# A change to a kernel

A Trainium2 kernel in Tile. Each change is traced through the code before it is run; then its result is given, and at the end why.

## The inputs

From the reference program:

~~~python
kernel_name = 'mk_pixart_seq_d1_seqx_r2_67aa4b'
~~~

The reference program's inputs, by name, type and shape:

~~~text
x: float32 [16, 1024, 512]
ctx_1024: float32 [16, 64, 512]
cond_1024: float32 [16, 512]
L0_xcond_Wq: float32 [512, 512]
L0_xcond_bq: float32 [512]
L0_xcond_Wkv: float32 [512, 1024]
L0_xcond_bkv: float32 [1024]
L0_xcond_Wp: float32 [512, 512]
L0_xcond_bp: float32 [512]
L0_xcond_Wss_q: float32 [512, 1024]
L0_xcond_bss_q: float32 [1024]
L0_xcond_Wss_kv: float32 [512, 1024]
L0_xcond_bss_kv: float32 [1024]
~~~

## The kernel

This version passes the check below.

~~~python
import math
from contextlib import ExitStack
import concourse.bass as bass
import concourse.tile as tile
from concourse import mybir
from concourse._compat import with_exitstack
from concourse.masks import make_identity
F32 = mybir.dt.float32
AF = mybir.ActivationFunctionType
ALU = mybir.AluOpType
AX = mybir.AxisListType
PSUM = bass.MemoryType.PSUM
P = 128
EPS = 1e-5
@with_exitstack
def cross_attention_block(
    ctx: ExitStack,
    tc: tile.TileContext,
    x: bass.AP,
    context: bass.AP,
    cond: bass.AP,
    w_q: bass.AP,
    b_q: bass.AP,
    w_kv: bass.AP,
    b_kv: bass.AP,
    w_p: bass.AP,
    b_p: bass.AP,
    w_ss_q: bass.AP,
    b_ss_q: bass.AP,
    w_ss_kv: bass.AP,
    b_ss_kv: bass.AP,
    out: bass.AP,
):
    nc = tc.nc
    B, LQ, H = x.shape
    LKV = context.shape[1]
    NH = 16
    DH = H // NH
    NC = H // P
    HPC = P // DH
    TB = 512
    NT = TB // P
    BPB = LQ // TB
    NB = B * BPB
    NJ = TB // 32
    HK = LKV // 2
    SCALE = 1.0 / math.sqrt(DH)
    assert H == 512 and 2 * LKV == P and BPB == 2 and NC == 4 and HPC == 4 and B == 16
    const = ctx.enter_context(tc.tile_pool(name="const", bufs=1))
    xpool = ctx.enter_context(tc.tile_pool(name="xpool", bufs=5))
    hpool = ctx.enter_context(tc.tile_pool(name="hpool", bufs=1))
    qpool = ctx.enter_context(tc.tile_pool(name="qpool", bufs=2))
    big = ctx.enter_context(tc.tile_pool(name="big", bufs=4))
    rpool = ctx.enter_context(tc.tile_pool(name="rpool", bufs=1))
    opool = ctx.enter_context(tc.tile_pool(name="opool", bufs=1))
    obpool = ctx.enter_context(tc.tile_pool(name="obpool", bufs=3))
    kvpool = ctx.enter_context(tc.tile_pool(name="kvpool", bufs=1))
    small = ctx.enter_context(tc.tile_pool(name="small", bufs=3))
    ps_s = ctx.enter_context(tc.tile_pool(name="ps_s", bufs=2, space=PSUM))
    ps_m = ctx.enter_context(tc.tile_pool(name="ps_m", bufs=4, space=PSUM))
    ctx.enter_context(tc.manual_schedule())
    def bank(name):
        return ps_m.tile([P, TB], F32, tag="mm", name=name)
    c_sb = const.tile([B, H], F32, name="c_sb")
    nc.sync.dma_start(c_sb, cond)
    NBR = 6 * NC
    brow = const.tile([NBR, P], F32, name="brow")
    at = 0
    for src, n in ((b_ss_q, 2 * NC), (b_ss_kv, 2 * NC), (b_q, NC), (b_kv[0:H], NC)):
        nc.sync.dma_start(brow[at : at + n, :], src.rearrange("(r f) -> r f", f=P))
        at += n
    ctx_tiles, x_tiles = {}, {}
    def load_context(b):
        t = kvpool.tile([P, H], F32, tag="ctx", name=f"ctx_{b}")
        nc.sync.dma_start(t, context[b : b + 2].rearrange("b k h -> (b k) h"))
        ctx_tiles[b] = t
    def load_x(i):
        b, s = divmod(i, BPB)
        t = xpool.tile([P, NT, H], F32, tag="x", name=f"x_{i}")
        nc.sync.dma_start(t, x[b, s * TB : (s + 1) * TB, :].rearrange("(t p) h -> p t h", p=P))
        x_tiles[i] = t
    load_context(0)
    w_ss = {}
    for name, w, eng in (("kv", w_ss_kv, nc.scalar), ("q", w_ss_q, nc.sync)):
        for j in range(2):
            t = big.tile([P, NC, H], F32, tag="big", name=f"wss_{name}_{j}")
            eng.dma_start(t, w[:, j * H : (j + 1) * H].rearrange("(c p) o -> p c o", p=P))
            w_ss[name, j] = t
    load_x(0)
    w_kv_sb = const.tile([P, NC, 2 * H], F32, name="w_kv_sb")
    nc.scalar.dma_start(w_kv_sb, w_kv.rearrange("(c p) o -> p c o", p=P))
    w_q_sb = const.tile([P, NC, H], F32, name="w_q_sb")
    nc.sync.dma_start(w_q_sb, w_q.rearrange("(c p) o -> p c o", p=P))
    load_x(1)
    b_v_sb = const.tile([P, P], F32, name="b_v_sb")
    for c in range(NC):
        nc.scalar.dma_start(
            b_v_sb[c * 32 : (c + 1) * 32, :],
            b_kv[H + c * P : H + (c + 1) * P].rearrange("(o h) -> o h", o=1).to_broadcast([32, P]),
        )
    b_p_sb = const.tile([P, H], F32, name="b_p_sb")
    nc.scalar.dma_start(b_p_sb, b_p.rearrange("(o h) -> o h", o=1).to_broadcast([P, H]))
    w_p_sb = const.tile([P, NC, H], F32, name="w_p_sb")
    nc.scalar.dma_start(w_p_sb, w_p.rearrange("(c p) o -> p c o", p=P))
    load_x(2)
    ident = const.tile([P, P], F32, name="ident")
    make_identity(nc, ident)
    eps_sb = const.tile([P, 1], F32, name="eps_sb")
    nc.vector.memset(eps_sb, EPS)
    pb = bank("pb")
    nc.tensor.transpose(pb[:, :NBR], brow, ident[:NBR, :NBR])
    bias_t = const.tile([P, NBR], F32, name="bias_t")
    nc.vector.tensor_copy(bias_t, pb[:, :NBR])
    bq_t = bias_t[:, 4 * NC : 5 * NC]
    bk_t = bias_t[:, 5 * NC : 6 * NC]
    silu = const.tile([B, H], F32, name="silu")
    nc.scalar.activation(silu, c_sb, AF.Exp, scale=-1.0)
    nc.vector.tensor_scalar_add(silu, silu, 1.0)
    nc.vector.reciprocal(silu, silu)
    nc.vector.tensor_mul(silu, silu, c_sb)
    pc = bank("pc")
    for c in range(NC):
        nc.tensor.transpose(
            pc[:, c * B : (c + 1) * B], silu[:, c * P : (c + 1) * P], ident[:B, :B]
        )
    silu_t = const.tile([P, NC, B], F32, name="silu_t")
    nc.vector.tensor_copy(silu_t.rearrange("p c b -> p (c b)"), pc[:, : NC * B])
    ss = {}
    def scale_shift(name, off):
        W = 2 * P
        pss = bank(f"pss_{name}")
        for c in range(NC):
            for p in range(4):
                nc.tensor.matmul(
                    pss[32 * p : 32 * p + B, :W],
                    lhsT=silu_t[:, c, :],
                    rhs=w_ss[name, p // 2][:, c, (p % 2) * W : (p % 2 + 1) * W],
                    start=(c == 0),
                    stop=(c == NC - 1),
                )
        rows = const.tile([P, W], F32, name=f"ssr_{name}")
        nc.vector.memset(rows, 0.0)
        for p in range(4):
            nc.vector.tensor_copy(rows[32 * p : 32 * p + B, :], pss[32 * p : 32 * p + B, :W])
        pst = bank(f"pst_{name}")
        for s in range(2):
            nc.tensor.transpose(pst[:, s * P : (s + 1) * P], rows[:, s * P : (s + 1) * P], ident)
        t = const.tile([P, 2 * NC, B], F32, name=f"ss_{name}")
        nc.vector.tensor_tensor(
            t.rearrange("f (p s) b -> f s p b", s=2),
            pst[:, : 2 * P].rearrange("f (s p b) -> f s p b", s=2, p=4)[:, :, :, :B],
            bias_t[:, off : off + 2 * NC]
            .rearrange("f (p s) -> f s p", s=2)
            .unsqueeze(3)
            .to_broadcast([P, 2, 4, B]),
            ALU.add,
        )
        nc.vector.tensor_scalar_add(t[:, :NC, :], t[:, :NC, :], 1.0)
        ss[name] = t
    def stats_rows(rows, tag):
        mv = small.tile([P, len(rows), 2], F32, tag=f"mv{tag}", name=f"mv{tag}")
        for j, r in enumerate(rows):
            bs = small.tile([P, 6], F32, tag="bs", name="bs")
            nc.vector.bn_stats(bs, r)
            nc.vector.bn_aggr(mv[:, j, :], bs)
        return mv
    def rstd_of(mv, n, tag):
        rstd = small.tile([P, 2, n], F32, tag=f"rstd{tag}", name=f"rstd{tag}")
        nc.scalar.activation(rstd[:, 0, :], mv[:, :, 1], AF.Sqrt, bias=eps_sb)
        nc.vector.reciprocal(rstd[:, 0, :], rstd[:, 0, :])
        nc.gpsimd.tensor_tensor(rstd[:, 1, :], mv[:, :, 0], rstd[:, 0, :], ALU.mult)
        nc.gpsimd.tensor_scalar(rstd[:, 1, :], rstd[:, 1, :], -1.0, None, ALU.mult)
        return rstd
    q_mv, kv_mv, q_rstd, kv_rstd = {}, {}, {}, {}
    def q_stats(i):
        q_mv[i] = stats_rows([x_tiles[i][:, t, :] for t in range(NT)], "q")
    def q_scale(i):
        q_rstd[i] = rstd_of(q_mv.pop(i), NT, "q")
    def kv_stats(b):
        kv_mv[b] = stats_rows([ctx_tiles[b]], "k")
    def kv_scale(b):
        kv_rstd[b] = rstd_of(kv_mv.pop(b), 1, "k")
    def normalise(dst, src, rstd, j):
        nc.scalar.activation(
            dst, src, AF.Identity, bias=rstd[:, 1, j : j + 1], scale=rstd[:, 0, j : j + 1]
        )
    h_tiles = {}
    def hidden(i):
        h = hpool.tile([P, NT, H], F32, tag="h", name=f"h_{i}")
        h_tiles[i] = h
    def hidden_rows(i, ts):
        for t in ts:
            normalise(h_tiles[i][:, t, :], x_tiles[i][:, t, :], q_rstd[i], t)
    def residual(i):
        for t in range(NT):
            nc.gpsimd.tensor_add(x_tiles[i][:, t, :], x_tiles[i][:, t, :], b_p_sb)
    k_tiles, v_tiles, xk_tiles, hk_tiles = {}, {}, {}, {}
    def context_hidden(b):
        hk = kvpool.tile([P, H], F32, tag="hk", name=f"hk_{b}")
        normalise(hk, ctx_tiles.pop(b), kv_rstd.pop(b), 0)
        hk_tiles[b] = hk
    def context_features(b):
        hk = hk_tiles.pop(b)
        pt = bank(f"pkt_{b}")
        for c in range(NC):
            nc.tensor.transpose(pt[:, c * P : (c + 1) * P], hk[:, c * P : (c + 1) * P], ident)
        xk = kvpool.tile([P, NC, P], F32, tag="xk", name=f"xk_{b}")
        sk = ss["kv"]
        for c in range(NC):
            for j in range(2):
                at = c * P + j * LKV
                nc.scalar.activation(
                    xk[:, c, j * LKV : (j + 1) * LKV],
                    pt[:, at : at + LKV],
                    AF.Identity,
                    scale=sk[:, c, b + j : b + j + 1],
                    bias=sk[:, NC + c, b + j : b + j + 1],
                )
        xk_tiles[b] = xk
    def keys(b):
        xk = xk_tiles[b]
        pk = bank(f"pk_{b}")
        for o in range(NC):
            for c in range(NC):
                nc.tensor.matmul(
                    pk[:, o * P : (o + 1) * P],
                    lhsT=w_kv_sb[:, c, o * P : (o + 1) * P],
                    rhs=xk[:, c, :],
                    start=(c == 0),
                    stop=(c == NC - 1),
                )
        kt = kvpool.tile([P, NC, P], F32, tag="kt", name=f"kt_{b}", bufs=2)
        nc.vector.tensor_tensor(
            kt,
            pk.rearrange("p (c k) -> p c k", c=NC),
            bk_t.unsqueeze(2).to_broadcast([P, NC, P]),
            ALU.add,
        )
        for j in range(2):
            k_tiles[b + j] = kt[:, :, j * LKV : (j + 1) * LKV]
    def values(b):
        xk = xk_tiles.pop(b)
        pv = bank(f"pv_{b}").rearrange("p (j z f) -> p j z f", j=2, z=2)
        for j in range(2):
            for z in range(2):
                at = j * LKV + z * HK
                for k in range(NC):
                    for c in range(NC):
                        nc.tensor.matmul(
                            pv[c * 32 : (c + 1) * 32, j, z, :],
                            lhsT=xk[:, k, at : at + HK],
                            rhs=w_kv_sb[:, k, H + c * P : H + (c + 1) * P],
                            start=(k == 0),
                            stop=(k == NC - 1),
                        )
        for j in range(2):
            vt = kvpool.tile([P, 2, P], F32, tag="vt", name=f"vt_{b + j}", bufs=4)
            nc.vector.tensor_tensor(
                vt, pv[:, j], b_v_sb.unsqueeze(1).to_broadcast([P, 2, P]), ALU.add
            )
            v_tiles[b + j] = vt
    xt_tiles, qt_tiles = {}, {}
    def features(i):
        b = i // BPB
        h = h_tiles.pop(i)
        sq = ss["q"]
        xt = qpool.tile([P, NC, TB], F32, tag="xt", name=f"xt_{i}", bufs=1)
        for c in range(NC):
            pt = bank(f"pxt_{i}_{c}")
            for t in range(NT):
                nc.tensor.transpose(
                    pt[:, t * P : (t + 1) * P], h[:, t, c * P : (c + 1) * P], ident
                )
            nc.scalar.activation(
                xt[:, c, :],
                pt,
                AF.Identity,
                bias=sq[:, NC + c, b : b + 1],
                scale=sq[:, c, b : b + 1],
            )
        xt_tiles[i] = xt
    def queries(i, o):
        xt = xt_tiles[i]
        if o == 0:
            qt_tiles[i] = qpool.tile([P, NC, TB], F32, tag="qt", name=f"qt_{i}")
        pq = bank(f"pq_{i}_{o}")
        for c in range(NC):
            nc.tensor.matmul(
                pq,
                lhsT=w_q_sb[:, c, o * P : (o + 1) * P],
                rhs=xt[:, c, :],
                start=(c == 0),
                stop=(c == NC - 1),
            )
        nc.scalar.activation(qt_tiles[i][:, o, :], pq, AF.Identity, bias=bq_t[:, o : o + 1])
    s_tiles, m_tiles = {}, {}
    def scores(i, z):
        kt, qt = k_tiles[i // BPB], qt_tiles[i]
        pss = [ps_s.tile([P, 2, TB], F32, tag="s", name=f"ps_{i}_{z}_{e}") for e in range(2)]
        for r in range(HPC):
            rows = slice(32 * r, 32 * r + 32)
            for c in range(NC):
                nc.tensor.matmul(
                    pss[r // 2][32 * c : 32 * c + 32, r % 2, :],
                    lhsT=kt[rows, c, z * HK : (z + 1) * HK],
                    rhs=qt[rows, c, :],
                    start=True,
                    stop=True,
                )
        if z == 0:
            m_tiles[i] = small.tile([P, 2, HPC, NJ], F32, tag="m2", name=f"m2_{i}")
        s_sb = big.tile([P, HPC, TB], F32, tag="big", name=f"s_{i}_{z}")
        for e in range(2):
            nc.vector.tensor_reduce(
                m_tiles[i][:, z, 2 * e : 2 * e + 2, :],
                pss[e].rearrange("p r (j a) -> p r j a", a=32),
                AX.X,
                ALU.max,
                apply_transpose=True,
            )
            nc.scalar.copy(s_sb[:, 2 * e : 2 * e + 2, :], pss[e])
        s_tiles[i, z] = s_sb
    def both(dst, src, op):
        nc.vector.tensor_reduce(dst, src.rearrange("p z r j -> p (r j) z"), AX.X, op)
    def spread(src, name):
        t = rpool.tile([P, HPC * TB], F32, tag="spread", name=name)
        nc.vector.transpose(t, src.unsqueeze(2).to_broadcast([P, HPC * NJ, 32]))
        return t.rearrange("p (r q) -> p r q", r=HPC)
    def shift(i):
        m = small.tile([P, HPC * NJ], F32, tag="m", name=f"m_{i}")
        both(m, m_tiles.pop(i), ALU.max)
        mb = spread(m, f"mb_{i}")
        for z in range(2):
            nc.gpsimd.tensor_tensor(s_tiles[i, z], s_tiles[i, z], mb, ALU.subtract)
    l_tiles = {}
    def weights(i, z):
        p = s_tiles[i, z]
        nc.scalar.activation(p, p, AF.Exp, scale=SCALE)
    def sums(i, z):
        if z == 0:
            l_tiles[i] = small.tile([P, 2, HPC, NJ], F32, tag="l2", name=f"l2_{i}")
        nc.vector.tensor_reduce(
            l_tiles[i][:, z],
            s_tiles[i, z].rearrange("p r (j a) -> p r j a", a=32),
            AX.X,
            ALU.add,
            apply_transpose=True,
        )
    def divide(i):
        v = small.tile([P, HPC * NJ], F32, tag="v", name=f"v_{i}")
        both(v, l_tiles.pop(i), ALU.add)
        nc.vector.reciprocal(v, v)
        vb = spread(v, f"vb_{i}")
        for z in range(2):
            nc.gpsimd.tensor_tensor(s_tiles[i, z], s_tiles[i, z], vb, ALU.mult)
    ot_tiles = {}
    def mix(i):
        vt = v_tiles[i // BPB]
        po = [ps_s.tile([P, 2, TB], F32, tag="s", name=f"po_{i}_{e}") for e in range(2)]
        for z in range(2):
            p = s_tiles.pop((i, z))
            for c in range(NC):
                rows = slice(32 * c, 32 * c + 32)
                for r in range(HPC):
                    nc.tensor.matmul(
                        po[c // 2][32 * r : 32 * r + 32, c % 2, :],
                        lhsT=vt[rows, z, 32 * r : 32 * r + 32],
                        rhs=p[rows, r, :],
                        start=(z == 0),
                        stop=(z == 1),
                    )
        ot = opool.tile([P, NC, TB], F32, tag="ot", name=f"ot_{i}")
        for e in range(2):
            nc.scalar.copy(ot[:, 2 * e : 2 * e + 2, :], po[e])
        ot_tiles[i] = ot
    def project(i, t):
        b, s = divmod(i, BPB)
        pp = bank(f"pp_{i}_{t}")
        for c in range(NC):
            nc.tensor.matmul(
                pp,
                lhsT=ot_tiles[i][:, c, t * P : (t + 1) * P],
                rhs=w_p_sb[:, c, :],
                start=(c == 0),
                stop=(c == NC - 1),
            )
        ob = obpool.tile([P, H], F32, tag="ob", name=f"ob_{i}_{t}")
        nc.vector.tensor_add(ob, pp, x_tiles[i][:, t, :])
        at_row = s * TB + t * P
        nc.sync.dma_start(out[b, at_row : at_row + P, :], ob)
        if t == NT - 1:
            x_tiles.pop(i)
    scale_shift("kv", 2 * NC)
    kv_stats(0)
    q_stats(0)
    kv_scale(0)
    q_scale(0)
    context_hidden(0)
    hidden(0)
    hidden_rows(0, range(NT))
    context_features(0)
    scale_shift("q", 0)
    features(0)
    q_stats(1)
    q_scale(1)
    keys(0)
    residual(0)
    for o in range(NC):
        queries(0, o)
    hidden(1)
    hidden_rows(1, range(NT))
    residual(1)
    features(1)
    values(0)
    q_stats(2)
    q_scale(2)
    for i in range(NB + 1):
        now, last, nxt, nxt2, nxt3 = i < NB, i > 0, i + 1 < NB, i + 2 < NB, i + 3 < NB
        kvb = i // 4 * 2 + 2
        kv = i % 4 if kvb < B else None
        if nxt3:
            load_x(i + 3)
        if kv == 0:
            load_context(kvb)
        if now:
            scores(i, 0)
        if nxt:
            queries(i + 1, 0)
        if now:
            scores(i, 1)
        if nxt:
            queries(i + 1, 1)
        if now:
            shift(i)
        if nxt2:
            hidden(i + 2)
            hidden_rows(i + 2, (0, 1))
        if last:
            mix(i - 1)
        if nxt3:
            q_stats(i + 3)
        if kv == 0:
            kv_stats(kvb)
        if nxt:
            queries(i + 1, 2)
        if now:
            weights(i, 0)
        if nxt2:
            hidden_rows(i + 2, (2, 3))
        if kv == 1:
            context_hidden(kvb)
        if now:
            sums(i, 0)
        if last:
            project(i - 1, 0)
        if now:
            weights(i, 1)
        if nxt:
            queries(i + 1, 3)
        if nxt2:
            residual(i + 2)
        if now:
            sums(i, 1)
        if nxt2:
            features(i + 2)
        if kv == 2:
            context_features(kvb)
        if now:
            divide(i)
        if last:
            project(i - 1, 1)
        if kv == 3:
            keys(kvb)
        if nxt3:
            q_scale(i + 3)
        if kv == 0:
            kv_scale(kvb)
        if last:
            project(i - 1, 2)
        if kv == 3:
            values(kvb)
        if last:
            project(i - 1, 3)
_INS = [
    "x",
    "ctx_1024",
    "cond_1024",
    "L0_xcond_Wq",
    "L0_xcond_bq",
    "L0_xcond_Wkv",
    "L0_xcond_bkv",
    "L0_xcond_Wp",
    "L0_xcond_bp",
    "L0_xcond_Wss_q",
    "L0_xcond_bss_q",
    "L0_xcond_Wss_kv",
    "L0_xcond_bss_kv",
]
_OUTS = [((16, 1024, 512), "float32")]
def kernel(**inputs):
    import numpy as _np
    import concourse.bacc as _bacc
    import concourse.tile as _tile
    from concourse import mybir as _mybir
    from concourse.bass_utils import run_bass_kernel_spmd as _run
    nc = _bacc.Bacc("TRN2", target_bir_lowering=False, num_devices=1)
    arrays, args = {}, []
    for name in _INS:
        a = _np.ascontiguousarray(inputs[name])
        arrays[f"in_{name}_dram"] = a
        args.append(nc.dram_tensor(f"in_{name}_dram", a.shape, _mybir.dt.from_np(a.dtype), kind="ExternalInput").ap())
    for i, (shape, dtype) in enumerate(_OUTS):
        dt = _mybir.dt.from_np(_np.dtype(dtype))
        args.append(nc.dram_tensor(f"out_{i}_dram", shape, dt, kind="ExternalOutput").ap())
    with _tile.TileContext(nc) as tc:
        cross_attention_block(tc, *args)
    r = _run(nc, [arrays], core_ids=[0])
    return r.results[0]["out_0_dram"]
~~~

## The check

Each version is built for the chip and then run in the instruction-level simulator with its race detector on. The run must end, and the outputs must be finite and agree with the reference within bounds. A version can fail by a data race, a semaphore race, a deadlock, NaN or inf, wrong values, a read of memory that it has not written, or a refusal by the build. The simulator fills memory that was never written with NaN and refuses most reads of bytes that still belong to an earlier tile. Tile gives a tile its slot at its first write; tiles of one tag take their slots in the order in which the code first writes them, while other ready work may be reordered; a deadlock over slots is found when the kernel is built.

## Change 1, to the kernel above

~~~diff
--- before.py
+++ after.py
@@ -47,9 +47,9 @@
     SCALE = 1.0 / math.sqrt(DH)
     assert H == 512 and 2 * LKV == P and BPB == 2 and NC == 4 and HPC == 4 and B == 16
     const = ctx.enter_context(tc.tile_pool(name="const", bufs=1))
-    xpool = ctx.enter_context(tc.tile_pool(name="xpool", bufs=5))
+    xpool = ctx.enter_context(tc.tile_pool(name="xpool", bufs=2))
     hpool = ctx.enter_context(tc.tile_pool(name="hpool", bufs=1))
-    qpool = ctx.enter_context(tc.tile_pool(name="qpool", bufs=2))
+    qpool = ctx.enter_context(tc.tile_pool(name="qpool", bufs=1))
     big = ctx.enter_context(tc.tile_pool(name="big", bufs=4))
     rpool = ctx.enter_context(tc.tile_pool(name="rpool", bufs=1))
     opool = ctx.enter_context(tc.tile_pool(name="opool", bufs=1))
@@ -69,7 +69,7 @@
     for src, n in ((b_ss_q, 2 * NC), (b_ss_kv, 2 * NC), (b_q, NC), (b_kv[0:H], NC)):
         nc.sync.dma_start(brow[at : at + n, :], src.rearrange("(r f) -> r f", f=P))
         at += n
-    ctx_tiles, x_tiles = {}, {}
+    ctx_tiles, x_tiles, r_tiles = {}, {}, {}
     def load_context(b):
         t = kvpool.tile([P, H], F32, tag="ctx", name=f"ctx_{b}")
         nc.sync.dma_start(t, context[b : b + 2].rearrange("b k h -> (b k) h"))
@@ -79,6 +79,14 @@
         t = xpool.tile([P, NT, H], F32, tag="x", name=f"x_{i}")
         nc.sync.dma_start(t, x[b, s * TB : (s + 1) * TB, :].rearrange("(t p) h -> p t h", p=P))
         x_tiles[i] = t
+    def by_group(a, i, g):
+        b, s = divmod(i, BPB)
+        return a[b, s * TB : (s + 1) * TB, :].rearrange("(t g p) h -> g t p h", t=NT, g=4)[g]
+    def load_residual(i):
+        r = xpool.tile([P, 4, H], F32, tag="r", name=f"r_{i}")
+        for g in range(4):
+            nc.sync.dma_start(r[:, g, :], by_group(x, i, g))
+        r_tiles[i] = r
     load_context(0)
     w_ss = {}
     for name, w, eng in (("kv", w_ss_kv, nc.scalar), ("q", w_ss_q, nc.sync)):
@@ -102,7 +110,7 @@
     nc.scalar.dma_start(b_p_sb, b_p.rearrange("(o h) -> o h", o=1).to_broadcast([P, H]))
     w_p_sb = const.tile([P, NC, H], F32, name="w_p_sb")
     nc.scalar.dma_start(w_p_sb, w_p.rearrange("(c p) o -> p c o", p=P))
-    load_x(2)
+    load_residual(0)
     ident = const.tile([P, P], F32, name="ident")
     make_identity(nc, ident)
     eps_sb = const.tile([P, 1], F32, name="eps_sb")
@@ -184,16 +192,12 @@
         nc.scalar.activation(
             dst, src, AF.Identity, bias=rstd[:, 1, j : j + 1], scale=rstd[:, 0, j : j + 1]
         )
-    h_tiles = {}
-    def hidden(i):
-        h = hpool.tile([P, NT, H], F32, tag="h", name=f"h_{i}")
-        h_tiles[i] = h
-    def hidden_rows(i, ts):
+    def hidden(i, ts):
         for t in ts:
-            normalise(h_tiles[i][:, t, :], x_tiles[i][:, t, :], q_rstd[i], t)
+            normalise(x_tiles[i][:, t, :], x_tiles[i][:, t, :], q_rstd[i], t)
     def residual(i):
-        for t in range(NT):
-            nc.gpsimd.tensor_add(x_tiles[i][:, t, :], x_tiles[i][:, t, :], b_p_sb)
+        for g in range(4):
+            nc.gpsimd.tensor_add(r_tiles[i][:, g, :], r_tiles[i][:, g, :], b_p_sb)
     k_tiles, v_tiles, xk_tiles, hk_tiles = {}, {}, {}, {}
     def context_hidden(b):
         hk = kvpool.tile([P, H], F32, tag="hk", name=f"hk_{b}")
@@ -259,40 +263,64 @@
                 vt, pv[:, j], b_v_sb.unsqueeze(1).to_broadcast([P, 2, P]), ALU.add
             )
             v_tiles[b + j] = vt
-    xt_tiles, qt_tiles = {}, {}
-    def features(i):
-        b = i // BPB
-        h = h_tiles.pop(i)
-        sq = ss["q"]
-        xt = qpool.tile([P, NC, TB], F32, tag="xt", name=f"xt_{i}", bufs=1)
+    xt_tiles, qt_tiles, wq_tiles, ht_tiles = {}, {}, {}, {}
+    bqs = const.tile([P, NC, B], F32, name="bqs")
+    def query_bias():
+        pbq = bank("pbq")
+        for o in range(NC):
+            for c in range(NC):
+                nc.tensor.matmul(
+                    pbq[:, o * B : (o + 1) * B],
+                    lhsT=w_q_sb[:, c, o * P : (o + 1) * P],
+                    rhs=ss["q"][:, NC + c, :],
+                    start=(c == 0),
+                    stop=(c == NC - 1),
+                )
+        nc.vector.tensor_tensor(
+            bqs,
+            pbq[:, : NC * B].rearrange("p (o b) -> p o b", o=NC),
+            bq_t.unsqueeze(2).to_broadcast([P, NC, B]),
+            ALU.add,
+        )
+    def query_weights(b):
+        t = qpool.tile([P, NC, H], F32, tag="wq", name=f"wq_{b}")
         for c in range(NC):
-            pt = bank(f"pxt_{i}_{c}")
-            for t in range(NT):
-                nc.tensor.transpose(
-                    pt[:, t * P : (t + 1) * P], h[:, t, c * P : (c + 1) * P], ident
+            nc.scalar.mul(t[:, c, :], w_q_sb[:, c, :], ss["q"][:, c, b : b + 1])
+        wq_tiles[b] = t
+    def turn(i, ts):
+        if ts[0] == 0:
+            ht_tiles[i] = hpool.tile([P, 4, NC, NT, 32], F32, tag="ht", name=f"ht_{i}")
+        for t in ts:
+            nc.vector.transpose(
+                ht_tiles[i][:, :, :, t, :].rearrange("p k c b -> p c k b"),
+                x_tiles[i][:, t, :].rearrange("p (c k b) -> p c k b", c=NC, k=4),
+            )
+        if ts[-1] == NT - 1:
+            x_tiles.pop(i)
+    def move(i):
+        ht = ht_tiles.pop(i)
+        xt = qpool.tile([P, 4, NC, NT * 32], F32, tag="xt", name=f"xt_{i}", bufs=2)
+        for k in range(4):
+            for g in range(4):
+                nc.sync.dma_start(
+                    xt[32 * k : 32 * k + 32, g],
+                    ht[32 * g : 32 * g + 32, k].rearrange("p c t b -> p c (t b)"),
                 )
-            nc.scalar.activation(
-                xt[:, c, :],
-                pt,
-                AF.Identity,
-                bias=sq[:, NC + c, b : b + 1],
-                scale=sq[:, c, b : b + 1],
-            )
         xt_tiles[i] = xt
     def queries(i, o):
-        xt = xt_tiles[i]
+        xt, b = xt_tiles[i], i // BPB
         if o == 0:
             qt_tiles[i] = qpool.tile([P, NC, TB], F32, tag="qt", name=f"qt_{i}")
         pq = bank(f"pq_{i}_{o}")
         for c in range(NC):
             nc.tensor.matmul(
-                pq,
-                lhsT=w_q_sb[:, c, o * P : (o + 1) * P],
-                rhs=xt[:, c, :],
+                pq.rearrange("p (g n) -> p g n", g=4),
+                lhsT=wq_tiles[b][:, c, o * P : (o + 1) * P],
+                rhs=xt[:, :, c, :],
                 start=(c == 0),
                 stop=(c == NC - 1),
             )
-        nc.scalar.activation(qt_tiles[i][:, o, :], pq, AF.Identity, bias=bq_t[:, o : o + 1])
+        nc.scalar.activation(qt_tiles[i][:, o, :], pq, AF.Identity, bias=bqs[:, o, b : b + 1])
     s_tiles, m_tiles = {}, {}
     def scores(i, z):
         kt, qt = k_tiles[i // BPB], qt_tiles[i]
@@ -373,49 +401,49 @@
         for e in range(2):
             nc.scalar.copy(ot[:, 2 * e : 2 * e + 2, :], po[e])
         ot_tiles[i] = ot
-    def project(i, t):
-        b, s = divmod(i, BPB)
-        pp = bank(f"pp_{i}_{t}")
+    def project(i, g):
+        pp = bank(f"pp_{i}_{g}")
         for c in range(NC):
             nc.tensor.matmul(
                 pp,
-                lhsT=ot_tiles[i][:, c, t * P : (t + 1) * P],
+                lhsT=ot_tiles[i][:, c, g * P : (g + 1) * P],
                 rhs=w_p_sb[:, c, :],
                 start=(c == 0),
                 stop=(c == NC - 1),
             )
-        ob = obpool.tile([P, H], F32, tag="ob", name=f"ob_{i}_{t}")
-        nc.vector.tensor_add(ob, pp, x_tiles[i][:, t, :])
-        at_row = s * TB + t * P
-        nc.sync.dma_start(out[b, at_row : at_row + P, :], ob)
-        if t == NT - 1:
-            x_tiles.pop(i)
+        ob = obpool.tile([P, H], F32, tag="ob", name=f"ob_{i}_{g}")
+        nc.vector.tensor_add(ob, pp, r_tiles[i][:, g, :])
+        nc.sync.dma_start(by_group(out, i, g), ob)
+        if g == 3:
+            r_tiles.pop(i)
     scale_shift("kv", 2 * NC)
     kv_stats(0)
     q_stats(0)
     kv_scale(0)
     q_scale(0)
     context_hidden(0)
-    hidden(0)
-    hidden_rows(0, range(NT))
+    hidden(0, range(NT))
+    turn(0, range(NT))
+    move(0)
+    load_x(2)
     context_features(0)
     scale_shift("q", 0)
-    features(0)
+    query_bias()
+    query_weights(0)
     q_stats(1)
     q_scale(1)
     keys(0)
     residual(0)
     for o in range(NC):
         queries(0, o)
-    hidden(1)
-    hidden_rows(1, range(NT))
-    residual(1)
-    features(1)
+    hidden(1, range(NT))
+    turn(1, range(NT))
+    move(1)
     values(0)
     q_stats(2)
     q_scale(2)
-    for i in range(NB + 1):
-        now, last, nxt, nxt2, nxt3 = i < NB, i > 0, i + 1 < NB, i + 2 < NB, i + 3 < NB
+    for i in range(NB + 2):
+        now, last, nxt, nxt2, nxt3 = i < NB, 0 < i <= NB, i + 1 < NB, i + 2 < NB, i + 3 < NB
         kvb = i // 4 * 2 + 2
         kv = i % 4 if kvb < B else None
         if nxt3:
@@ -424,63 +452,62 @@
             load_context(kvb)
         if now:
             scores(i, 0)
+        if i > 1:
+            project(i - 2, 3)
+        if now:
+            scores(i, 1)
+            shift(i)
         if nxt:
             queries(i + 1, 0)
-        if now:
-            scores(i, 1)
-        if nxt:
-            queries(i + 1, 1)
-        if now:
-            shift(i)
+            load_residual(i + 1)
         if nxt2:
-            hidden(i + 2)
-            hidden_rows(i + 2, (0, 1))
+            hidden(i + 2, (0, 1))
         if last:
             mix(i - 1)
+        if nxt2:
+            hidden(i + 2, (2, 3))
+        if kv == 1:
+            context_hidden(kvb)
         if nxt3:
             q_stats(i + 3)
         if kv == 0:
             kv_stats(kvb)
+        if nxt2:
+            turn(i + 2, range(NT))
+            move(i + 2)
         if nxt:
-            queries(i + 1, 2)
+            queries(i + 1, 1)
         if now:
             weights(i, 0)
-        if nxt2:
-            hidden_rows(i + 2, (2, 3))
-        if kv == 1:
-            context_hidden(kvb)
-        if now:
             sums(i, 0)
         if last:
             project(i - 1, 0)
         if now:
             weights(i, 1)
         if nxt:
-            queries(i + 1, 3)
-        if nxt2:
-            residual(i + 2)
+            queries(i + 1, 2)
+            residual(i + 1)
         if now:
             sums(i, 1)
-        if nxt2:
-            features(i + 2)
-        if kv == 2:
-            context_features(kvb)
-        if now:
             divide(i)
         if last:
             project(i - 1, 1)
-        if kv == 3:
-            keys(kvb)
         if nxt3:
             q_scale(i + 3)
         if kv == 0:
             kv_scale(kvb)
-        if last:
-            project(i - 1, 2)
+        if kv == 2:
+            context_features(kvb)
+        if kv == 3:
+            keys(kvb)
+        if nxt:
+            queries(i + 1, 3)
+        if nxt2 and (i + 2) % BPB == 0:
+            query_weights((i + 2) // BPB)
         if kv == 3:
             values(kvb)
         if last:
-            project(i - 1, 3)
+            project(i - 1, 2)
 _INS = [
     "x",
     "ctx_1024",
~~~

### Trace

1. The diff in order.
 - `xpool` goes from 5 to 2 buffers, shared per tag by `x` and the new `r`. `qpool` goes from 2 to 1, which governs `qt` and the new `wq`.
 - `by_group` and `load_residual` are new: tag `r`, [128,4,512] fp32, filled by four sync DMAs.
 - `load_x(2)` leaves its place, and `load_residual(0)` takes it.
 - `hidden` normalises `x` in place. `residual` adds `b_p_sb` into `r`.
 - PE transposes in `features` become `turn` (VectorE 32x32, tag `ht`) and `move` (16 DMAs, tag `xt`, bufs=2).
 - `query_bias` and `query_weights` fold scale and shift into the bias and the weights.
 - `project(i, g)` reads `r` and stores by group.
 - The loop runs to NB+2 and `project(.., 3)` moves one iteration later.

2. Space. Before: x 5x8 KiB, h 8, xt 8, qt 16 = 72 KiB. After: x 16, r 16, ht 8, wq 8, xt 16, qt 8 = 72 KiB, plus 256 bytes of `bqs`. Growth is 256 bytes, so it likely still fits.

3. Does the block transpose put features on the right partitions? `turn` gives `ht[32g+f, k, c, t, a]` = token t*128+32g+a, feature c*128+32k+f. `move` copies partitions 32g..32g+31, block k, to `xt[32k+f, g, c, t*32+a]`. Partition 32k+f then carries feature c*128+32k+f, matching `w_q_sb[:, c, :]`. Each operand steps partitions in dim 0 only, as the Trainium skill requires. In `turn` both sides have shape [128,4,4,32], with the 32-element runs contiguous. The mapping closes.

4. Does the column order survive? Column g*128+t*32+a is token t*128+32g+a. `by_group` gives rows in the order (t, p) for a fixed g, so partition t*32+a of `r[:, g, :]` holds the same token, and `out` is stored through the same view. The softmax reduces over keys per query, with 32-query blocks kept whole, so a permutation of queries is harmless. The DMA pairs a [128,512] side with a [4,32,512] side. The element counts agree at 65536; whether the builder demands equal shapes is not shown. That leaves a doubt, not a finding.

5. Does the algebra hold? The query is W^T(s*h + d) + b. `query_weights` multiplies row feature by `ss["q"][:, c, b]`; `bqs` is W^T d + b with d at `NC + c`. In bank `pbq` each 16-column group finishes its four matmuls before the next `start=True`. By the Trainium skill's PSUM page, that start clears bits, not data, so completed groups stay. `query_bias` follows `scale_shift("q", 0)`. Values close.

6. `x` with two slots: `load_x(2)` follows `turn(0)`. At i=0 `load_x(3)` needs x_1, whose last access is `turn(1)` in the prologue. At i=10 `load_x(13)` needs x_11, turned at i=9. At i=28 `load_x(31)` needs x_29, turned at i=27. `q_stats(i+3)` precedes the in-place `hidden` of the next iteration. Closed.

7. `qt` with one slot: `queries(i + 1, 0)` now comes after `scores(i, 1)`, the last reader of qt_i. `wq` with one slot: at i=0 `query_weights(1)` comes after `queries(1, 3)`, the last user of wq_0, and before `queries(2, 0)` at i=1. `xt` with two: `move(2)` at i=0 replaces xt_0, read in the prologue. `ht` with one: each `move` precedes the next `turn`. `ot` with one: `project(i - 2, 3)` precedes `mix(i - 1)`. All close.

8. `r` with two slots. Who holds them?
 - Prologue: r_0 takes one slot.
 - i=0: `load_residual(i + 1)` gives r_1 the other.
 - i=1: `load_residual(2)` needs a third tile or the release of r_0. r_0 is read by `nc.vector.tensor_add(ob, pp, r_tiles[i][:, g, :])` in `project(0, 0)`, `project(0, 1)`, `project(0, 2)` later in i=1, and in `project(0, 3)` at i=2. r_1 is read only from i=2 on. Neither slot is free.

9. Can the wait be met later? The DMA for r_2 waits on `project(0, 3)`. Behind it on the sync queue, in the written order, stand `move(3)` and the stores of `project(0, 0)`, `project(0, 1)` and `project(0, 2)`. `obpool` has three slots, so `project(0, 3)` needs the `ob` of `project(0, 0)`, whose store is queued behind the r_2 load. That closes a cycle: r_2 load -> `project(0, 3)` add -> ob slot -> store of `project(0, 0)` -> r_2 load.

10. A second cycle exists on GpSimd. `residual(2)` in i=1 waits for r_2; `divide(1)` follows it on the same engine, and GpSimd's queue is strict FIFO by the Trainium skill. Does that reach `project(0, 3)`? At i=2 that call stands before `mix(1)` and needs only ot_0 and r_0, so this path by itself does not close a cycle. Step 9's does.

11. Could reordering help? Hoisting `project(0, 3)` and the stores over the r_2 load would break the cycle, since their data needs only `mix(0)`. But the block runs under `ctx.enter_context(tc.manual_schedule())`, whose name indicates the written order is kept, and the earlier pool sizes fit the written order: x_{i-1} to x_{i+3} live makes exactly 5. Under that order r_2 cannot get a slot.

12. Tail: i=32 runs `project(30, 3)` and `project(31, 0..2)`, i=33 runs `project(31, 3)`; `last` is false at 33. kvb is 18, so kv is None. `vt` has four slots and `kt` two. These close.

13. Weighing. Layout, algebra and the other pools hold. Tag `r` needs three live tiles and has two, from i=1 on, and the release it waits for lies in a later iteration behind a sync queue it blocks. The forecast is a deadlock over slots, found at the build. Residual doubts are the unequal DMA shapes (a refusal) and a scheduler free enough to hoist `project(0, 3)` (a pass).

Verdict before the run: it deadlocks (chance of passing: 17 in 100).

### Result

The version deadlocked.

~~~text
DeadlockException: Deadlock detected!
Tile r_2_710 (needed by I-711, InstDMACopy from kernel.py::88) is waiting for a slot of tag 'r' of pool 'xpool' (bufs=2); all of that tag's slots are held by r_0_127, r_1_551.
Tile ob_0_3_887 (needed by I-888, InstTensorTensor from kernel.py::415) is waiting for a slot of tag 'ob' of pool 'obpool' (bufs=3); all of that tag's slots are held by ob_0_0_807, ob_0_1_834, ob_0_2_853.
If the tiles on a line above must be live at the same time, raise bufs= for their tag or give some of them another tag.
  line 542, in kernel: with _tile.TileContext(nc) as tc:
~~~

## Trying a fix

Steps 8 and 9 found this fault: r_2_710 is the third live `r` against r_0_127 and r_1_551, and ob_0_3_887 behind ob_0_0_807, ob_0_1_834 and ob_0_2_853 is the second edge. Loading each residual one iteration later keeps bufs=2 sufficient.

~~~diff
--- before.py
+++ after.py
@@ -460,5 +460,6 @@
         if nxt:
             queries(i + 1, 0)
-            load_residual(i + 1)
+        if now and last:
+            load_residual(i)
         if nxt2:
             hidden(i + 2, (0, 1))
@@ -487,5 +488,6 @@
         if nxt:
             queries(i + 1, 2)
-            residual(i + 1)
+        if now and last:
+            residual(i)
         if now:
             sums(i, 1)
~~~

At iteration i, r_i takes the slot of r_{i-2}, whose last reader `project(i - 2, 3)` is written earlier; r_i gets its bias in iteration i and is read from i+1. Indices 1 to 31 load once each, beside r_0. No space is added. The `ob` wait then clears, since earlier stores no longer stand behind a blocked load. Remaining risk: values or simulator faults in the new transpose and permuted DMAs that the deadlock hid. Chance of passing: 85 in 100.

The patched version passed the check.

The run confirms that two `r` slots suffice in build and simulator, values included; the patched version was not run on a chip. The patch cures the fault. It gives up the load and bias add of r_1 to r_31 one iteration ahead. "Loading each residual one iteration later" is false for r_0, whose load stays in the prologue. A third `r` slot, 8 KiB more, is another place to mend, untested. The two hunks passed together only.

## Why change 1 failed

The deciding rule comes from the stated check: a tile takes its slot at its first write, so the first DMA of a load waits for the last use of the tile that it replaces. That last use must not depend on anything queued behind the load.

Before the change `x` itself held the residual, with `b_p_sb` added into it, and its five slots covered x_{i-1} to x_{i+3}, and `project(i - 1, 3)` closed iteration i, before the next `load_x`. The link over the sync queue is read from the code under `tc.manual_schedule()`.

On a chip. The build stops while the instructions are being ordered, so no program exists and nothing reaches a chip.

The trace in hindsight. Steps 8 and 9 decided it, and both waits that they predict occurred.

Step 8 has one false phrase, "r_1 is read only from i=2 on". `residual(i + 1)` at i=0 already reads and rewrites r_1; only its projections start at i=2. The conclusion is unaffected, since r_1 is still needed later. Step 10 is also false where it says that `project(0, 3)` "needs only ot_0 and r_0": its add needs an `ob` slot too. Its opening, "A second cycle exists on GpSimd", is false as well: the wait of `residual(2)` holds back `divide(1)`, but the release of r_0 does not depend on either, as the step's own end says of that path. The verdict rests on neither phrase.

Step 11 inferred the kept order from the name `manual_schedule`, and the result agrees with that inference. The DMA shape doubt of step 4 is settled for build and simulator by the patched version, which keeps `by_group`. No second fault appeared.

To carry over. When a change moves a tile's last read later or the load of a later tile of its tag earlier, count the tag's live tiles at that load. Then check whether the releasing instruction depends in any way on work queued behind the load; here it needed another pool's slot, freed only by a store behind that load.
